# A change to a kernel

A Trainium2 kernel in Tile for eight cores. Each change is traced through the code before it is run; then its result is given, and at the end why.

## The inputs

From the reference program:

~~~python
kernel_name = 'mk_seq_postln_d1_jaxref_r4_25c299'
_drawn_inputs = setup_float32
def setup_float32(seed: int=0):
    np.random.seed(seed)
    _w = jnp.asarray
    def _L0_attn_setup():
        import jax, jax.numpy as jnp
        import numpy as np
        EPS = 1.1920929e-07
        NUM_HEADS = 16
        SOFTCAP = 50.0
        def rms_norm(x):
            return x * jax.lax.rsqrt(jnp.mean(x * x, axis=-1, keepdims=True) + EPS)
        key = jax.random.key(0)
        ks = jax.random.split(key, 5)
        B, S, D = (2, 512, 256)
        x = jax.random.normal(ks[0], (B, S, D), dtype=jnp.float32)
        w_q = jax.random.normal(ks[1], (D, D), dtype=jnp.float32) * 0.02
        w_k = jax.random.normal(ks[2], (D, D), dtype=jnp.float32) * 0.02
        w_v = jax.random.normal(ks[3], (D, D), dtype=jnp.float32) * 0.02
        w_o = jax.random.normal(ks[4], (D, D), dtype=jnp.float32) * 0.02
        return {'x': x, 'w_q': w_q, 'w_k': w_k, 'w_v': w_v, 'w_o': w_o}
    _L0_attn_in = _L0_attn_setup()
    def _L0_ffn_setup():
        import jax, jax.numpy as jnp
        import numpy as np
        EMB = 256
        FF = 4 * EMB
        def _ternary(w):
            scale = jnp.maximum(jnp.mean(jnp.abs(w)), 1e-08)
            w_t = jnp.clip(jnp.round(w / scale), -1.0, 1.0)
            return w + jax.lax.stop_gradient(w_t - w)
        key = jax.random.key(0)
        kx, k1, k2, kb1, kb2 = jax.random.split(key, 5)
        x = jax.random.normal(kx, (4, 512, EMB), dtype=jnp.float32)
        lim1 = 1.0 / np.sqrt(EMB)
        lim2 = 1.0 / np.sqrt(FF)
        W1 = jax.random.uniform(k1, (FF, EMB), jnp.float32, -lim1, lim1)
        b1 = jax.random.uniform(kb1, (FF,), jnp.float32, -lim1, lim1)
        W2 = jax.random.uniform(k2, (EMB, FF), jnp.float32, -lim2, lim2)
        b2 = jax.random.uniform(kb2, (EMB,), jnp.float32, -lim2, lim2)
        return {'x': x, 'W1': W1, 'b1': b1, 'W2': W2, 'b2': b2}
    _L0_ffn_in = _L0_ffn_setup()
    _d = {'L0_attn_x': _L0_attn_in['x'], 'L0_attn_w_q': _L0_attn_in['w_q'], 'L0_attn_w_k': _L0_attn_in['w_k'], 'L0_attn_w_v': _L0_attn_in['w_v'], 'L0_attn_w_o': _L0_attn_in['w_o'], 'L0_ffn_W1': _L0_ffn_in['W1'], 'L0_ffn_b1': _L0_ffn_in['b1'], 'L0_ffn_W2': _L0_ffn_in['W2'], 'L0_ffn_b2': _L0_ffn_in['b2']}
    _x0 = _d['L0_attn_x']
    _d['L0_attn_x'] = jax.random.normal(jax.random.fold_in(jax.random.key(0), 1), (4, 1024, 256), dtype=_x0.dtype)
    del _x0
    return _d
def setup_float32(seed=0):
    import zlib
    import numpy as np
    out = dict(_drawn_inputs(seed))
    spreads = {}
    factors = {'L0_attn_w_q': 5.643,
     'L0_attn_w_k': 5.554,
     'L0_attn_w_v': 4.208,
     'L0_attn_w_o': 4.227,
     'L0_ffn_b1': 23.418,
     'L0_ffn_b2': 64.0}
    for name, (base, spread) in spreads.items():
        noise = np.random.default_rng([zlib.crc32(name.encode()), seed]).standard_normal(out[name].shape)
        drawn = base * np.exp(spread * noise) if base else spread * noise
        out[name] = jnp.asarray(drawn.astype(out[name].dtype))
    for name, factor in factors.items():
        out[name] = (out[name] * factor).astype(out[name].dtype)
    return out
def setup_inputs():
    return {k: jnp.asarray(v).astype(jnp.bfloat16) for k, v in setup_float32(0).items()}
~~~

## The kernel

This version passes the check below. Parts that the changes do not touch are left out, as marked.

~~~python
import math
import numpy as np
import ml_dtypes
import concourse.bass as bass
import concourse.tile as tile
from concourse import mybir
from concourse.libnrt import logical_to_physical_core_id, PhysicalAddress
from concourse.replica_groups import get_dma_mask_from_physical
BF = mybir.dt.bfloat16
F32 = mybir.dt.float32
F16 = mybir.dt.float16
ALU = mybir.AluOpType
ACT = mybir.ActivationFunctionType
AX = mybir.AxisListType
S = 1024
D = 256
NQ = 512
EPS_RMS = 1.1920929e-07
EPS_LN = 1e-5
CAP = 50.0
SHIFT = 4.0
LIMIT = 0.0
FF = 1024
ORDER = (0, 1, 2, 3)
def input_shard_spec():
    return {"L0_attn_x": (("core_a", "core_b"), None, None)}
def _consts():
    p = np.arange(128)
    b16 = (p[:, None] // 16 == p[None, :] // 16) / 16.0
    sel = np.zeros((4, 128, 128))
    for j in range(4):
        for i in range(16):
            for e in range(2):
                sel[e, 32 * j + i, 32 * j + 16 * e + i] = 1
                sel[2 + e, 32 * j + 16 + i, 32 * j + 16 * e + i] = 1
    i = np.arange(32)
    seen = [np.concatenate([2 * i[None, :] + r >= (p % 64)[:, None]] + 2 * [64 + 2 * i[None, :] + r >= p[:, None]], axis=1)
            for r in range(2)]
    par = np.zeros((128, 2))
    par[:, 0] = (p // 16) % 2 == 0
    par[:, 1] = (p // 16) % 2 == 1
    b = np.concatenate([b16, *seen, sel[0], sel[1], sel[2], sel[3]], axis=1)
    hide = np.concatenate([-4.0 * (np.arange(256)[None, :] > 2 * p[:, None] + r) for r in range(2)], axis=1)
    return b.astype(ml_dtypes.bfloat16), par.astype(np.float32), hide.astype(ml_dtypes.bfloat16)
def _plan(t):
    full = []
    for c in range(t):
        for j in range(4):
            bank = []
            for i in range(4):
                e, kb = divmod(4 * c + i, 2 * t)
                bank.append((e, kb, 128 * i, 0, 128, False))
            full.append((j, bank))
    diag = []
    for j in range(4):
        bank = [(e, 2 * t, 64 * e, 64, 64, False) for e in range(2)]
        for u in range(2):
            at, q = 128 + 96 * u, 64 * u
            for e in range(2):
                bank.append((e, 2 * t + u, at, q, 32, True))
            for e in range(2):
                bank.append((e, 2 * t + u, at + 32 + 32 * e, q + 32, 32, False))
        diag.append((j, bank))
    groups = [(512, full[i:i + 2]) for i in range(0, len(full), 2)]
    return groups + [(320, diag[0:2]), (320, diag[2:4])]
def kernel(tc, ins, outs):
# ... lines 67 to 70 left out
    par_r = pid % 2
# ... lines 72 to 76 left out
    with ExitStack() as ctx, tc.manual_schedule():
        cst = ctx.enter_context(tc.sbuf_pool(name="cst", bufs=1))
        big = ctx.enter_context(tc.sbuf_pool(name="big", bufs=1))
        wk = ctx.enter_context(tc.sbuf_pool(name="wk", bufs=2))
        ident_t = cst.tile([128, 128], BF, name="ident_t")
        warm = cst.tile([128, 512], BF, name="warm")
        eps_r = cst.tile([128, 1], F32, name="eps_r")
        shift = cst.tile([128, 1], F32, name="shift")
        mhalf = cst.tile([128, 1], F32, name="mhalf")
        junk = cst.tile([128, 1], F32, name="junk")
# ... lines 87 to 91 left out
        ident = ident_t[:]
        c_b = cst.tile([128, 832], BF, name="c_b")
        c_p = cst.tile([128, 2], F32, name="c_p")
        c_h = cst.tile([128, 256], BF, name="c_h")
        b16 = c_b[:, 0:128]
        xb = big.tile([128, 8, D], BF, name="xb")
        xv = x[0].rearrange("(k p) d -> p k d", p=128)
        wq = big.tile([128, 2, D], BF, name="wq")
        wkk = big.tile([128, 2, D], BF, name="wkk")
        wv = big.tile([128, 2, D], BF, name="wv")
        wo = big.tile([128, 2, D], BF, name="wo")
        w1tn = big.tile([128, 2, 2048], BF, name="w1tn")
        w1 = w1tn[:, 0, :].rearrange("p (t d) -> p t d", t=8)
        w2 = big.tile([128, 2, FF], BF, name="w2")
        xq = big.tile([128, 4, D], BF, name="xq")
# ... lines 107 to 119 left out
        b1 = cst.tile([128, FF], BF, name="b1")
        b1c = cst.tile([8, 128], BF, name="b1c")
        b1T = cst.tile([128, 8], F32, name="b1T")
        b2 = cst.tile([128, D], BF, name="b2")
        ones_f = cst.tile([128, 128], F32, name="ones_f")
        ones_r = cst.tile([128, 256], BF, name="ones_r")
        vaug = big.tile([128, 8, 16, 32], BF, name="vaug")
        vlow = big.tile([128, 8, 16, 32], BF, name="vlow")
# ... lines 128 to 137 left out
        recv = [big.tile([128, 8, D], BF, name=f"recv{t}") for t in range(4)]
        cc = ctx.enter_context(tc.collective(
            replica_groups=[list(range(8))], shared_outs=[r[:] for r in recv], sems=4))
        xT = big.tile([128, 2, S], BF, name="xT")
        wqT = big.tile([128, 2, D], BF, name="wqT")
        wkT = big.tile([128, 2, D], BF, name="wkT")
        wvT = big.tile([128, 2, D], BF, name="wvT")
        woT = big.tile([128, 2, D], BF, name="woT")
        kT = big.tile([128, 2, S], BF, name="kT")
        qf = big.tile([128, 2, NQ], BF, name="qf")
        qx = [big.tile([128, 2, NQ], BF, name=f"qx{e}") for e in range(2)]
        kz = big.tile([128, 2, 8, 128], BF, name="kz")
        msk = cst.tile([128, 96], BF, name="msk")
        low = cst.tile([128, 96], F16, name="low")
        with tc.psum_pool(name="pro", bufs=1) as pro, tc.sbuf_pool(name="prow", bufs=3) as prow:
            def bank(dt, cols, tag="bank", bufs=6):
                return pro.tile([128, cols], dt, name=tag, tag=tag, bufs=bufs)
            def transpose_w(w, wT, tag="bank", bufs=6):
                ps = bank(BF, 1024, tag, bufs)
                for t in range(2):
                    for kt in range(2):
                        nc.tensor.transpose(ps[:, kt * 256 + t * 128: kt * 256 + t * 128 + 128],
                                            w[:, t, kt * 128:(kt + 1) * 128], ident)
                nc.vector.tensor_copy(out=wT[:], in_=ps[:, 0:512].rearrange("p (k d) -> p k d", k=2))
            def transpose_x(half):
                for kt in range(2):
                    ps = bank(BF, 1024)
                    for bk in range(4):
                        nc.tensor.transpose(ps[:, bk * 128:(bk + 1) * 128], xb[:, half * 4 + bk, kt * 128:(kt + 1) * 128], ident)
                    nc.vector.tensor_copy(out=xT[:, kt, half * 512:(half + 1) * 512], in_=ps[:, 0:512])
            wps = bank(F32, 512)
            for _ in range(5):
                nc.tensor.matmul(wps[:], warm[:, 0:128], warm[:], start=True, stop=True)
            transpose_w(wkk, wkT)
            transpose_x(0)
            xTq = xT[:].rearrange("p k (i two) -> p k i two", two=2)
            def project(u):
                kind, T, half = u["kind"], u["T"], u["half"]
                ps = u["ps"] = bank(F32, 512, u["tag"], u["bufs"])
                for kt in range(2):
                    if kind == "k":
                        nc.tensor.matmul(ps[:], wkT[:, kt, T * 128:(T + 1) * 128], xT[:, kt, half * 512:(half + 1) * 512],
                                         start=kt == 0, stop=kt == 1)
                if kind == "q":
                    for Tq in range(2):
                        for kt in range(2):
                            rhs = xTq[:, kt, half * 256:(half + 1) * 256, bass.ds(par_r, 1)].rearrange("p i o -> p (i o)")
                            nc.tensor.matmul(ps[:, 256 * Tq:256 * Tq + 256], wqT[:, kt, Tq * 128:(Tq + 1) * 128], rhs,
                                             start=kt == 0, stop=kt == 1)
                u["sq"] = prow.tile([128, 512], BF, name="sq")
                nc.scalar.activation(out=u["sq"][:], in_=ps[:], func=ACT.Square)
            def norm(u):
                kind, T, half, ps = u["kind"], u["T"], u["half"], u["ps"]
                ms = bank(F32, 512, u["tag"], u["bufs"])
                nc.tensor.matmul(ms[:], b16, u["sq"][:], start=True, stop=True)
                rs = prow.tile([128, 512], F32, name="rs")
                nc.scalar.activation(out=rs[:], in_=ms[:], func=ACT.Abs_reciprocal_sqrt, bias=eps_r[:])
                if kind == "k":
                    dst = kT[:, T, half * 512:(half + 1) * 512]
                    nc.vector.tensor_tensor(out=dst, in0=ps[:], in1=rs[:], op=ALU.mult)
                    eng = nc.vector if (T, half) == (0, 0) else nc.gpsimd
                    low = dst.rearrange("p (k c) -> p k c", c=128)[:, :, 0:64]
                    for e in range(2):
                        eng.tensor_scalar(out=kz[:, T, 4 * half:4 * half + 4, 64 * e:64 * e + 64], in0=low,
                                          scalar1=c_p[:, e:e + 1], scalar2=None, op0=ALU.mult)
                else:
                    dst = qf[:, :, half * 256:(half + 1) * 256]
                    nc.vector.tensor_tensor(out=dst, in0=ps[:].rearrange("p (t i) -> p t i", t=2),
                                            in1=rs[:].rearrange("p (t i) -> p t i", t=2), op=ALU.mult)
                    for e in range(2):
                        nc.vector.tensor_scalar(out=qx[e][:, :, half * 256:(half + 1) * 256], in0=dst,
                                                scalar1=c_p[:, e:e + 1], scalar2=None, op0=ALU.mult)
            units = [dict(kind=k, T=T, half=h, tag="bank", bufs=6)
                     for h in range(2) for k, T in (("k", 0), ("k", 1), ("q", 0))]
            units[-1].update(tag="late", bufs=2)
            project(units[0])
            project(units[1])
            transpose_w(wq, wqT)
            transpose_x(1)
            norm(units[0])
            project(units[2])
            norm(units[1])
            project(units[3])
            norm(units[2])
            project(units[4])
            nc.vector.tensor_copy(
                out=msk[:].unsqueeze(1),
                in_=c_b[:, 128:320].rearrange("p (two i) -> p two i", two=2)[:, bass.ds(par_r, 1), :])
            norm(units[3])
            project(units[5])
            norm(units[4])
            transpose_w(wv, wvT)
            norm(units[5])
        psum = ctx.enter_context(tc.psum_pool(name="ps", bufs=1, reuse_waits="tile"))
        w1T = big.tile([128, 2, FF], BF, name="w1T")
        w2T = big.tile([128, 8, D], BF, name="w2T")
        def values(kb2):
            ps = psum.tile([128, 512], F32, name="v", tag="m", bufs=2)
            for u in range(2):
                kb = kb2 * 2 + u
                for kt in range(2):
                    nc.tensor.matmul(ps[:, u * 256:(u + 1) * 256], xT[:, kt, kb * 128:(kb + 1) * 128],
                                     wvT[:, kt, :], start=kt == 0, stop=kt == 1)
            nc.vector.tensor_copy(out=vaug[:, kb2 * 2:kb2 * 2 + 2, :, 0:16],
                                  in_=ps[:].rearrange("p (u h i) -> p u h i", u=2, h=16))
            for e in range(2):
                nc.gpsimd.tensor_copy(
                    out=vlow[64 * e:64 * e + 64, 2 * kb2:2 * kb2 + 2].rearrange("p k (h e) i -> p k h e i", e=2)[:, :, :, e, :],
                    in_=vaug[0:64, 2 * kb2:2 * kb2 + 2].rearrange("p k (h e) i -> p k h e i", e=2)[:, :, :, e, :])
        def wo_weights():
            ps = psum.tile([128, 1024], BF, name="m", tag="m", bufs=2)
            for t in range(2):
                for kt in range(2):
                    nc.tensor.transpose(ps[:, kt * 256 + t * 128: kt * 256 + t * 128 + 128],
                                        wo[:, t, kt * 128:(kt + 1) * 128], ident)
            nc.tensor.transpose(ps[:, 512:520], b1c[:], ident[0:8, 0:8])
            nc.vector.tensor_copy(out=woT[:], in_=ps[:, 0:512].rearrange("p (k d) -> p k d", k=2))
            nc.vector.tensor_copy(out=b1T[:], in_=ps[:, 512:520])
        def ternary(w, tn, nm):
            flat = w.rearrange("p a b -> p (a b)")
            sums = cst.tile([128, 4], F32, name=f"sum{nm}")
            tot = cst.tile([128, 1], F32, name=f"tot{nm}")
            thr = cst.tile([128, 3], F32, name=f"thr{nm}")
            def absolute(pc):
                nc.vector.tensor_reduce(out=sums[:, pc:pc + 1], in_=flat[:, pc * 512:(pc + 1) * 512], axis=AX.X, op=ALU.add,
                                        apply_absolute_value=True)
            def total():
                nc.vector.tensor_reduce(out=tot[:], in_=sums[:], axis=AX.X, op=ALU.add)
            def threshold():
                pt = psum.tile([128, 512], F32, name="m", tag="m", bufs=2)
                nc.tensor.matmul(pt[:, 0:1], ones_f[:], tot[:], start=True, stop=True)
                nc.vector.tensor_scalar(out=thr[:, 0:1], in0=pt[:, 0:1], scalar1=1.0 / (FF * D), scalar2=1e-8, op0=ALU.mult, op1=ALU.max)
                nc.vector.tensor_scalar(out=thr[:, 1:2], in0=thr[:, 0:1], scalar1=0.5, scalar2=None, op0=ALU.mult)
                nc.vector.tensor_scalar(out=thr[:, 2:3], in0=thr[:, 0:1], scalar1=-0.5, scalar2=None, op0=ALU.mult)
            def cut(pc):
                sl = slice(pc * 512, (pc + 1) * 512)
                neg = wk.tile([128, 512], BF, name="neg")
                nc.vector.tensor_scalar(out=neg[:], in0=flat[:, sl], scalar1=thr[:, 2:3], scalar2=None, op0=ALU.is_lt)
                nc.vector.scalar_tensor_tensor(out=tn[:, sl], in0=flat[:, sl], scalar=thr[:, 1:2], in1=neg[:],
                                               op0=ALU.is_gt, op1=ALU.subtract)
            return absolute, total, threshold, cut
        def w1_transpose(t1, kt):
            t1v = t1.rearrange("p (t d) -> p t d", t=8)
            ps = psum.tile([128, 1024], BF, name="m", tag="m", bufs=2)
            for ft in range(8):
                nc.tensor.transpose(ps[:, ft * 128:(ft + 1) * 128], t1v[:, ft, kt * 128:(kt + 1) * 128], ident)
            nc.vector.tensor_copy(out=w1T[:, kt, :], in_=ps[:])
        def w2_transpose(t2, f4):
            t2v = t2.rearrange("p (t f) -> p t f", t=2)
            ps = psum.tile([128, 1024], BF, name="m", tag="m", bufs=2)
            for u in range(4):
                for ot in range(2):
                    nc.tensor.transpose(ps[:, u * 256 + ot * 128:u * 256 + ot * 128 + 128],
                                        t2v[:, ot, (f4 * 4 + u) * 128:(f4 * 4 + u + 1) * 128], ident)
            nc.vector.tensor_copy(out=w2T[:, f4 * 4:(f4 + 1) * 4, :], in_=ps[:].rearrange("p (u d) -> p u d", u=4))
# ... lines 293 to 295 left out
        def make_tile(t):
# ... lines 297 to 303 left out
            c.yT = [big.tile([128, 2, 128], BF, name=f"yT{t}{T}") for T in range(2)]
            c.zT = wk.tile([128, 2, 128], BF, name="zT", bufs=4)
            c.h = wk.tile([128, 8, 128], F32, name="h", bufs=3) if t != ORDER[-1] else None
            c.hT = wk.tile([128, 8, 128], BF, name="hT", bufs=4)
# ... lines 308 to 312 left out
        def scores(g):
            sc = g.sc = psum.tile([128, 2, 512], F32, name="sc", tag="sc", bufs=2)
            for i in range(len(g.banks[0][1])):
                for b, (j, bank) in enumerate(g.banks):
                    e, kb, col, q0, w, shared = bank[i]
                    q0 += 128 * g.c.t
                    if shared and e:
                        continue
                    keys = kz[32 * j:32 * j + 32, g.T, kb, :] if shared else kT[32 * j:32 * j + 32, g.T, kb * 128:(kb + 1) * 128]
                    rhs = qf if shared else qx[e]
                    nc.tensor.matmul(sc[:, b, col:col + w], keys, rhs[32 * j:32 * j + 32, g.T, q0:q0 + w], start=True, stop=True)
        def tanh(g, st):
            if st.th is None:
                st.th = wk.tile([128, 3072], F16, name="th", bufs=3)
            n = g.cols * len(g.banks)
            g.at = st.size
            st.size += n
            nc.scalar.activation(out=st.th[:, g.at:g.at + n].rearrange("p (b w) -> p b w", w=g.cols),
                                 in_=g.sc[:, 0:len(g.banks), 0:g.cols], func=ACT.Tanh, scale=1.0 / (4.0 * CAP))
            if st is steps[-1]:
                v = st.th[:, g.at:g.at + n].rearrange("p (b w) -> p b w", w=g.cols)
                v = v[:, :, 128:320].rearrange("p b (u w) -> p b u w", u=2)
                nc.vector.tensor_tensor(out=v, in0=v, op=ALU.add,
                                        in1=low[:].unsqueeze(1).unsqueeze(1).to_broadcast([128, len(g.banks), 2, 96]))
        def exps(st):
            st.pt = wk.tile([128, 3072], BF, name="pt", bufs=3)
            nc.scalar.activation(out=st.pt[:, 0:st.size], in_=st.th[:, 0:st.size], func=ACT.Exp, scale=CAP, bias=shift[:])
            for g in st.groups:
                g.p = st.pt[:, g.at:g.at + g.cols * len(g.banks)].rearrange("p (b w) -> p b w", w=g.cols)
                if g.cols == 320 and st is not steps[-1]:
                    v = g.p[:, :, 128:320].rearrange("p b (u w) -> p b u w", u=2)
                    nc.vector.tensor_tensor(out=v, in0=v, op=ALU.mult,
                                            in1=msk[:].unsqueeze(1).unsqueeze(1).to_broadcast([128, len(g.banks), 2, 96]))
        def pairs(groups):
            out = []
            for g in groups:
                if out and len(out[-1]) == 1 and out[-1][0].T == g.T and out[-1][0].c is g.c and out[-1][0].cols == g.cols \
                        and not {j for j, _ in out[-1][0].banks} & {j for j, _ in g.banks}:
                    out[-1].append(g)
                else:
                    out.append([g])
            return out
        def pv(groups):
            for pair in pairs(groups):
                c, T = pair[0].c, pair[0].T
                if c.acc[T] is None:
                    c.acc[T] = psum.tile([128, 2, 256], F32, name="acc", tag="acc", bufs=2)
                acc = c.acc[T]
                for i in range(len(pair[0].banks[0][1])):
                    for g, b, j, bank in [(g, b, j, bank) for g in pair for b, (j, bank) in enumerate(g.banks)]:
                        e, kb, col, q0, w, shared = bank[i]
                        h = 8 * T + 2 * j + e
                        c.left[T] -= 1
                        first = (T, j) not in c.seen
                        c.seen.add((T, j))
                        val = vlow if shared else vaug
                        nc.tensor.matmul(acc[32 * j:32 * j + 32, e, q0:q0 + w], val[:, kb, h, :],
                                         g.p[:, b, col:col + w], start=first, stop=c.left[T] < 4,
                                         skip_group_check=True)
                if c.left[T] == 0:
                    ev = c.evs[T] = wk.tile([128, 2, 128], BF, name="ev", bufs=3)
                    nc.vector.tensor_copy(out=ev[:], in_=acc[:, :, 0:128])
                    if c.t != ORDER[-1] or T == 0:
                        push(on_pe, 2, normalize, c, T)
        def normalize(c, T):
            ev = c.evs[T]
            yl = psum.tile([128, 2, 128], F32, name="m", tag="m", bufs=2)
            for k in (1, 0):
                for e in range(2):
                    nc.tensor.matmul(yl[:, k, :], selv[:, 2 * k + e, :], ev[:, e, :], start=e == 0, stop=e == 1)
            rl = wk.tile([128, 128], F32, name="rl")
            nc.vector.reciprocal(out=rl[:], in_=yl[:, 1, :])
            nc.vector.tensor_tensor(out=c.yT[T][:, 0, :], in0=yl[:, 0, :], in1=rl[:], op=ALU.mult)
            if T == 1:
                push(on_pe, 2, attn_out, c)
        unsafe = []
        drm = ctx.enter_context(tc.tile_pool(name="drm", bufs=1, space=bass.MemoryType.DRAM))
        flag = cst.tile([1, 1], mybir.dt.int32, name="flag")
        DECIDERS = [mybir.EngineType.PE, mybir.EngineType.Pool]
        def check():
            sq = big.tile([128, 2, S], mybir.dt.int16, name="sq")
            for i, src in enumerate((kT[:, 0, :], kT[:, 1, :], qf[:].rearrange("p a b -> p (a b)"))):
                nc.gpsimd.tensor_tensor(out=sq[:, min(i, 1), :].bitcast(BF), in0=src, in1=src, op=ALU.mult)
                if i:
                    nc.gpsimd.tensor_tensor(out=sq[:, 0, :], in0=sq[:, 0, :], in1=sq[:, 1, :], op=ALU.max)
            n = S // 2
            while n:
                nc.gpsimd.tensor_tensor(out=sq[:, 0, 0:n], in0=sq[:, 0, 0:n], in1=sq[:, 0, n:2 * n], op=ALU.max)
                n //= 2
            most = cst.tile([1, 1], F32, name="most")
            nc.gpsimd.tensor_reduce(out=most[:], in_=sq[:, 0, 0:1].bitcast(BF), axis=AX.C, op=ALU.max)
            nc.gpsimd.tensor_scalar(out=flag[:], in0=most[:], scalar1=LIMIT, scalar2=None, op0=ALU.is_gt)
            push(on_pe, 14, decide)
        def decide():
            unsafe.append(nc.values_load(flag[0:1, 0:1], engines=DECIDERS, min_val=0, max_val=1))
            for arm in tc.Switch({mybir.EngineType.Pool: unsafe[0]}, 2):
                if arm:
                    exact()
        def exact():
            pool = nc.gpsimd
            qd = drm.tile([D, NQ], BF, name="qd")
            kd = drm.tile([D, S], BF, name="kd")
            vd = drm.tile([16, S, 16], BF, name="vd")
            yd = drm.tile([128, D], BF, name="yd")
            num = big.tile([128, 2], F32, name="num")
            kv = xb[:].rearrange("p a b -> p (a b)")
            prod = w1tn[:].rearrange("p a b -> p (a b)").bitcast(F32)
            qb = big.tile([128, 16], BF, name="qb")
            u = big.tile([128, S], F32, name="ue")
            w = big.tile([128, 256], F32, name="we")
            y = big.tile([128, 16], F32, name="y16")
            ye = big.tile([128, D], BF, name="ye")
            yt = big.tile([128, 128], BF, name="yt")
            pool.memset(num[:, 0:1], math.e)
            pool.memset(num[:, 1:2], -1.0)
            pool.dma_start(out=qd[:].rearrange("(T p) i -> p T i", p=128), in_=qf[:])
            pool.dma_start(out=kd[:].rearrange("(T p) i -> p T i", p=128), in_=kT[:])
            for kb in range(8):
                pool.dma_start(out=vd[:, kb * 128:(kb + 1) * 128, :].rearrange("h p d -> p h d"), in_=vaug[:, kb, :, 0:16])
            def fold(buf, n, op):
                while n > 1:
                    n //= 2
                    op(buf[:, 0:n], buf[:, n:2 * n])
            def add(a, b):
                pool.tensor_tensor(out=a, in0=a, in1=b, op=ALU.add)
            def larger(a, b):
                pool.tensor_tensor(out=a, in0=a, in1=b, op=ALU.subtract)
                pool.tensor_scalar(out=a, in0=a, scalar1=0.0, scalar2=None, op0=ALU.max)
                add(a, b)
            def power(buf):
                pool.tensor_tensor(out=buf, in0=num[:, 0:1].to_broadcast([128, 128]), in1=buf, op=ALU.pow)
            for c in tiles:
                for h in range(16):
                    pool.dma_start(out=qb[:], in_=qd[16 * h:16 * h + 16, 128 * c.t:128 * c.t + 128].rearrange("d i -> i d"))
                    blocks = [u[:, 128 * b:128 * b + 128] for b in range(2 * c.t + 2)]
                    for b, ub in enumerate(blocks):
                        kb = kv.rearrange("p (d k) -> p d k", d=16)
                        pd = prod.rearrange("p (d k) -> p d k", d=16)
                        pool.dma_start(out=kb, in_=kd[16 * h:16 * h + 16, 128 * b:128 * b + 128].unsqueeze(0).to_broadcast([128, 16, 128]))
                        pool.tensor_tensor(out=pd, in0=kb, in1=qb[:].unsqueeze(2).to_broadcast([128, 16, 128]), op=ALU.mult)
                        fold(pd, 16, add)
                        pool.tensor_scalar(out=ub, in0=pd[:, 0], scalar1=2.0 / (4.0 * CAP), scalar2=None, op0=ALU.mult)
                        power(ub)
                        pool.tensor_scalar(out=ub, in0=ub, scalar1=1.0, scalar2=None, op0=ALU.add)
                        pool.tensor_tensor(out=ub, in0=ub, in1=num[:, 1:2].to_broadcast([128, 128]), op=ALU.pow)
                        pool.tensor_scalar(out=ub, in0=ub, scalar1=-2.0, scalar2=1.0, op0=ALU.mult, op1=ALU.add)
                    pool.tensor_tensor(out=u[:, 256 * c.t:256 * c.t + 256], in0=u[:, 256 * c.t:256 * c.t + 256], in1=c_h[:], op=ALU.add)
                    top, den = w[:, 0:128], w[:, 128:256]
                    pool.tensor_copy(out=top, in_=blocks[0])
# ... lines 462 to 488 left out
        def moments(src):
            st = wk.tile([128, 6], F32, name="st", bufs=4)
            nc.vector.bn_stats(out=st[:], in_=src)
            return st
        def spread(st):
            mv = wk.tile([128, 2], F32, name="mv", bufs=4)
            ve = wk.tile([128, 1], F32, name="ve", bufs=4)
            rstd = wk.tile([128, 1], F32, name="rstd", bufs=4)
            nc.vector.bn_aggr(out=mv[:], in_=st[:])
            nc.vector.tensor_scalar(out=ve[:], in0=mv[:, 1:2], scalar1=EPS_LN, scalar2=None, op0=ALU.add)
            nc.gpsimd.tensor_tensor(out=rstd[:], in0=ve[:], in1=mhalf[:], op=ALU.pow)
            return mv, rstd
        def project_out(c, halves):
            if 0 in halves:
                c.wops = psum.tile([128, 512], F32, name="m", tag="m", bufs=2)
            for J in halves:
                nc.tensor.matmul(c.wops[:, 0:256], c.yT[J][:, bass.ds(unsafe[0], 1), :].rearrange("p o q -> p (o q)"), woT[:, J, :],
                                 start=J == 0, stop=J == 1)
        def attn_out(c):
            project_out(c, (0, 1) if c is not cz else (1,))
            wops = c.wops
            c.r = wk.tile([128, 256], F32, name="r", bufs=3)
            nc.vector.tensor_tensor(out=c.r[:], in0=wops[:, 0:256], in1=xq[:, c.t, :], op=ALU.add)
            c.st = moments(c.r[:])
            if c is not cz:
                c.st = spread(c.st)
                push(on_dve, 1, normed_rows, c)
        def normed_rows(c):
            mv, rstd = c.st
            c.zb = wk.tile([128, 256], BF, name="zb", bufs=3)
            nc.vector.tensor_scalar(out=c.zb[:], in0=c.r[:], scalar1=mv[:, 0:1], scalar2=rstd[:], op0=ALU.subtract, op1=ALU.mult)
            c.z = wk.tile([128, 256], F32, name="z", bufs=4)
            if c is not cz:
                nc.gpsimd.tensor_scalar(out=c.z[:], in0=c.r[:], scalar1=mv[:, 0:1], scalar2=rstd[:], op0=ALU.subtract, op1=ALU.mult)
            push(on_pe, 1, turned_rows, c)
        def turned_rows(c):
            tp = psum.tile([128, 1024], BF, name="m", tag="m", bufs=2)
            for kt in range(2):
                nc.tensor.transpose(tp[:, kt * 128:(kt + 1) * 128], c.zb[:, kt * 128:(kt + 1) * 128], ident)
            nc.vector.tensor_copy(out=c.zT[:], in_=tp[:, 0:256].rearrange("p (k q) -> p k q", k=2))
            if c is not cz:
                nc.gpsimd.tensor_tensor(out=c.z[:], in0=c.z[:], in1=b2[:], op=ALU.add)
                push(on_pe, 1, hidden, c, 0)
                push(on_pe, 2, hidden, c, 4)
        def bias(hp, f):
            for u in range(2):
                nc.tensor.matmul(hp[:, u, :], b1[:, (f + u) * 128:(f + u + 1) * 128], ones_r[:, 0:128], start=u == 0, stop=False,
                                 skip_group_check=True)
        def up(hp, c, f, biased=False):
            for u in range(2 if biased else 4):
                for kt in range(2):
                    nc.tensor.matmul(hp[:, u, :], w1T[:, kt, (f + u) * 128:(f + u + 1) * 128], c.zT[:, kt, :],
                                     start=kt == 0 and not biased, stop=kt == 1, skip_group_check=biased)
        def hidden(c, f):
            hp = psum.tile([128, 4, 128], F32, name="m", tag="m", bufs=2)
            up(hp, c, f)
            nc.vector.tensor_tensor(out=c.h[:, f:f + 4, :], in0=hp[:], in1=b1T[:, f:f + 4].unsqueeze(2).to_broadcast([128, 4, 128]),
                                    op=ALU.add)
        def down(fp, c, f, biased=False):
            for ft in range(f, f + 4):
                nc.tensor.matmul(fp, c.hT[:, ft, :], w2T[:, ft, :], start=ft == 0 and not biased, stop=ft == 7)
        def residual(fp, c):
            c.r2 = wk.tile([128, 256], F32, name="r2", bufs=4)
            nc.vector.tensor_tensor(out=c.r2[:], in0=fp, in1=c.z[:], op=ALU.add)
        def result(c):
            mv, rstd = c.scale
            c.ob = big.tile([128, D], BF, name=f"ob{c.t}")
            nc.vector.tensor_scalar(out=c.ob[:], in0=c.r2[:], scalar1=mv[:, 0:1], scalar2=rstd[:], op0=ALU.subtract, op1=ALU.mult)
        def ship(cs):
            for arm in tc.SwitchCoreId([mybir.EngineType.Pool, mybir.EngineType.SP], n=256):
                rank = arm.logical % 8
                root = logical_to_physical_core_id(arm.logical - rank, arm.node_id_4, trn_type="TRN2")
                pa = PhysicalAddress.from_phys(root, node_id=arm.node_id_4)
                mask = get_dma_mask_from_physical(int(arm) % 128, root)
                use = [e for e in range(16) if mask >> e & 1][:8]
                for c in cs if rank else ():
                    cc.remote_dma(recv[c.t][:, rank, :], c.ob[:], remote_sem=cc.sems[c.t], pid=pa.pnc,
                                  routing_id=pa.rid, dma_engine_mask=sum(1 << e for e in use))
                if rank == 0:
                    if ca in cs:
                        cc.wait_entry_barrier(synchronizes=[r[:] for r in recv])
                    for c in cs:
                        nc.gpsimd.tensor_copy(out=recv[c.t][:, 0, :], in_=c.ob[:])
                        cc.wait_inc(cc.sems[c.t], 56, acquire=[recv[c.t][:]])
                        ov = out[:, 256 * c.t:256 * (c.t + 1), :].rearrange("b (p two) d -> p b (two d)", two=2)
                        rv = recv[c.t][:].rearrange("p (b two) d -> p b (two d)", two=2)
                        nc.sync.dma_start(out=ov, in_=rv)
        slots = [0]
        on_pe, on_dve = [], []
        def push(queue, delay, f, *a):
            queue.append((slots[0] + delay, f, a))
        def slot():
            slots[0] += 1
            for queue in (on_dve, on_pe):
                for i, (ready, f, a) in enumerate(queue):
                    if ready <= slots[0] and (f is not hidden or weights_done) and (f is not attn_out or unsafe) \
                            and (f is not decide or weights_done):
                        del queue[i]
                        f(*a)
                        break
        weights_done = []
        def weight_chain(w, tn, nm, transposes, then):
            absolute, total, threshold, cut = ternary(w, tn, nm)
            def sums(pc):
                absolute(pc)
                if pc < 3:
                    push(on_dve, 1, sums, pc + 1)
                else:
                    total()
                    push(on_pe, 1, limit)
            def limit():
                threshold()
                push(on_dve, 1, cuts, 0)
            def cuts(pc):
                cut(pc)
                if pc < 3:
                    push(on_dve, 1, cuts, pc + 1)
                else:
                    push(on_pe, 1, turn, 0)
            def turn(k):
                transposes(tn, k)
                if k == 0:
                    push(on_pe, 1, turn, 1)
                else:
                    then()
            push(on_dve, 1, sums, 0)
        for kb2 in range(1, 4):
            push(on_pe, 4 * kb2 - 3, values, kb2)
        push(on_pe, 2, check)
        push(on_pe, 2, wo_weights)
        tn2 = big.tile([128, 2048], BF, name="tn2")
        weight_chain(w1, w1tn[:, 1, :], "1", w1_transpose, lambda: (
            weights_done.append(1), weight_chain(w2[:], tn2[:], "2", w2_transpose, lambda: None)))
        tiles = [make_tile(t) for t in ORDER]
        groups = []
        for c in tiles:
            for T in range(2):
                for cols, banks in c.plan:
                    g = Group()
                    g.c, g.T, g.cols, g.banks = c, T, cols, banks
                    groups.append(g)
        steps = []
        for i, g in enumerate(groups):
            n = g.cols * len(g.banks)
            if i in (0, 2, len(groups) - 2) or steps[-1].cols + n > 3072:
                st = Step()
                st.groups, st.cols, st.size, st.th = [], 0, 0, None
                steps.append(st)
            steps[-1].groups.append(g)
            steps[-1].cols += n
        nc.gpsimd.tensor_scalar(out=low[:], in0=msk[:], scalar1=4.0, scalar2=-4.0, op0=ALU.mult, op1=ALU.add)
        todo = list(groups[2:])
        def advance(st, before):
            n = len(st.groups)
            before = pairs(before)
            for i, g in enumerate(st.groups):
                tanh(g, st)
                if todo:
                    scores(todo.pop(0))
                for pair in before[i * len(before) // n:(i + 1) * len(before) // n]:
                    pv(pair)
                slot()
        scores(groups[0])
        scores(groups[1])
        values(0)
        for g in steps[0].groups:
            tanh(g, steps[0])
            scores(todo.pop(0))
        ca, cb, cd, cz = tiles
        for k, st in enumerate(steps):
            before = steps[k - 1].groups if k else []
            if k + 1 < len(steps):
                advance(steps[k + 1], before)
            else:
                while on_pe or on_dve:
                    slot()
                hp = [psum.tile([128, 2, 128], F32, name=f"hp{f}", tag=tag, bufs=2) for f, tag in ((0, "sc"), (1, "acc"))]
                fpa = psum.tile([128, 256], F32, name="fpa", tag="sc", bufs=2)
                for f in range(2):
                    bias(hp[f][:], 2 * f)
                wps = psum.tile([128, 512], F32, name="wps", tag="m", bufs=2)
                for _ in range(4):
                    nc.tensor.matmul(wps[:], warm[:, 0:128], warm[:], start=True, stop=True)
                pv(before)
            exps(st)
# ... lines 674 to 678 left out
        hp.append(psum.tile([128, 4, 128], F32, name="hp2", tag="acc", bufs=2))
        for _ in range(2):
            nc.tensor.matmul(hp[2][:].rearrange("p a b -> p (a b)"), warm[:, 0:128], warm[:], start=True, stop=True)
        bias(hp[2][:], 4)
        down(fpa[:], ca, 0)
# ... lines 684 to 688 left out
        fpb = psum.tile([128, 256], F32, name="fpb", tag="m", bufs=2)
        down(fpb[:], cb, 0)
        down(fpb[:], cb, 4)
        fpd = psum.tile([128, 256], F32, name="fpd", tag="sc", bufs=2)
# ... lines 693 to 695 left out
        off = wk.tile([128, 1], F32, name="off")
# ... lines 697 to 711 left out
        fpz = psum.tile([128, 256], F32, name="fpz", tag="m", bufs=2)
        nc.tensor.matmul(fpz[:], ident, b2[:], start=True, stop=False)
        hp.append(psum.tile([128, 2, 128], F32, name="hp3", tag="m", bufs=2))
# ... lines 715 to 726 left out
~~~

## The check

Each version is built for the chip and then run in the instruction-level simulator with its race detector on. The run must end, and the outputs must be finite and agree with the reference within bounds. A version can fail by a data race, a semaphore race, a deadlock, NaN or inf, wrong values, a read of memory that it has not written, or a refusal by the build. The simulator fills memory that was never written with NaN and refuses most reads of bytes that still belong to an earlier tile. Tile gives a tile its slot at its first write; tiles of one tag take their slots in the order in which the code first writes them, while other ready work may be reordered; a deadlock over slots is found when the kernel is built. The race detector takes semaphore waits and drains, with what follows from them, as order. Queue order serves between TensorE's matmuls and transposes, except in the row-tile case below; on another engine it does not order a compute instruction's write after an earlier compute instruction's read, whatever the distance. It also counts as data races, when nothing orders them, two engines on one PSUM bank and 32-partition quadrant, reads included; two matmuls from different row tiles of one tiling mode into one bank and quadrant; and two Pool instructions in which different Q7 cores both read or both write the same 16 partitions, the cores being counted from each operand's start partition. A wait on an engine's compute instruction covers its earlier compute instructions. Most reads of SBUF or PSUM bytes last written under another tensor's name are refused, padding included.

## Change 1, to the kernel above

~~~diff
--- before.py
+++ after.py
@@ -19,7 +19,7 @@
 EPS_LN = 1e-5
 CAP = 50.0
 SHIFT = 4.0
-LIMIT = 0.0
+LIMIT = 18.0
 FF = 1024
 ORDER = (0, 1, 2, 3)
 def input_shard_spec():
@@ -195,10 +195,9 @@
                 if kind == "k":
                     dst = kT[:, T, half * 512:(half + 1) * 512]
                     nc.vector.tensor_tensor(out=dst, in0=ps[:], in1=rs[:], op=ALU.mult)
-                    eng = nc.vector if (T, half) == (0, 0) else nc.gpsimd
                     low = dst.rearrange("p (k c) -> p k c", c=128)[:, :, 0:64]
                     for e in range(2):
-                        eng.tensor_scalar(out=kz[:, T, 4 * half:4 * half + 4, 64 * e:64 * e + 64], in0=low,
+                        nc.vector.tensor_scalar(out=kz[:, T, 4 * half:4 * half + 4, 64 * e:64 * e + 64], in0=low,
                                           scalar1=c_p[:, e:e + 1], scalar2=None, op0=ALU.mult)
                 else:
                     dst = qf[:, :, half * 256:(half + 1) * 256]
@@ -207,28 +206,100 @@
                     for e in range(2):
                         nc.vector.tensor_scalar(out=qx[e][:, :, half * 256:(half + 1) * 256], in0=dst,
                                                 scalar1=c_p[:, e:e + 1], scalar2=None, op0=ALU.mult)
-            units = [dict(kind=k, T=T, half=h, tag="bank", bufs=6)
-                     for h in range(2) for k, T in (("k", 0), ("k", 1), ("q", 0))]
-            units[-1].update(tag="late", bufs=2)
+            units = [dict(kind=k, T=T, half=0, tag="bank", bufs=6) for k, T in (("k", 0), ("k", 1), ("q", 0))]
             project(units[0])
             project(units[1])
             transpose_w(wq, wqT)
-            transpose_x(1)
             norm(units[0])
             project(units[2])
             norm(units[1])
-            project(units[3])
             norm(units[2])
-            project(units[4])
             nc.vector.tensor_copy(
                 out=msk[:].unsqueeze(1),
                 in_=c_b[:, 128:320].rearrange("p (two i) -> p two i", two=2)[:, bass.ds(par_r, 1), :])
-            norm(units[3])
-            project(units[5])
-            norm(units[4])
-            transpose_w(wv, wvT)
-            norm(units[5])
         psum = ctx.enter_context(tc.psum_pool(name="ps", bufs=1, reuse_waits="tile"))
+        def turn_wv():
+            ps = psum.tile([128, 1024], BF, name="m", tag="m", bufs=2)
+            for t in range(2):
+                for kt in range(2):
+                    nc.tensor.transpose(ps[:, kt * 256 + t * 128: kt * 256 + t * 128 + 128],
+                                        wv[:, t, kt * 128:(kt + 1) * 128], ident)
+            nc.vector.tensor_copy(out=wvT[:], in_=ps[:, 0:512].rearrange("p (k d) -> p k d", k=2))
+        def turn_x():
+            ps = psum.tile([128, 1024], BF, name="m", tag="m", bufs=2)
+            for kt in range(2):
+                for bk in range(4):
+                    nc.tensor.transpose(ps[:, kt * 512 + bk * 128:kt * 512 + bk * 128 + 128],
+                                        xb[:, 4 + bk, kt * 128:(kt + 1) * 128], ident)
+            nc.vector.tensor_copy(out=xT[:, :, 512:1024], in_=ps[:].rearrange("p (k c) -> p k c", k=2))
+        spare = big.tile([128, S], F32, name="spare")
+        sq = big.tile([128, 2, S], mybir.dt.int16, name="sq")
+        roots = sq[:].bitcast(F32).rearrange("p a b -> p (a b)")
+        late = [dict(kind="q", T=0, rs=roots[:, 0:512]), dict(kind="k", T=0, rs=roots[:, 512:1024]),
+                dict(kind="k", T=1, rs=spare[:, 512:1024])]
+        ident_f = cst.tile([128, 128], F32, name="ident_f")
+        nc.gpsimd.tensor_copy(out=ident_f[:], in_=ident)
+        def late_project(u):
+            ps = psum.tile([128, 512], F32, name="m", tag="m", bufs=2)
+            if u["kind"] == "k":
+                for kt in range(2):
+                    nc.tensor.matmul(ps[:], wkT[:, kt, u["T"] * 128:u["T"] * 128 + 128], xT[:, kt, 512:1024],
+                                     start=kt == 0, stop=kt == 1)
+            else:
+                for T in range(2):
+                    for kt in range(2):
+                        rhs = xTq[:, kt, 256:512, bass.ds(par_r, 1)].rearrange("p i o -> p (i o)")
+                        nc.tensor.matmul(ps[:, 256 * T:256 * T + 256], wqT[:, kt, T * 128:T * 128 + 128], rhs,
+                                         start=kt == 0, stop=kt == 1)
+            raw = u["raw"] = wk.tile([128, 512], F32, name="raw", bufs=2) if u["T"] == 0 else spare[:, 0:512]
+            nc.vector.tensor_copy(out=raw[:], in_=ps[:])
+            u["sq"] = wk.tile([128, 512], BF, name="lsq", bufs=3)
+            nc.gpsimd.tensor_tensor(out=u["sq"][:], in0=raw[:], in1=raw[:], op=ALU.mult)
+            if u is late[-1]:
+                push(urgent, 2, late_roots)
+        def late_roots():
+            ms = psum.tile([128, 512], F32, name="m", tag="m", bufs=2)
+            for i, u in enumerate(late):
+                for b in range(4):
+                    at = 32 * i + 8 * b
+                    nc.tensor.matmul(ms[:, at:at + 8], u["sq"][:, 128 * b:128 * b + 128], b16.rearrange("p (h i) -> p h i", i=16)[:, :, 0],
+                                     start=True, stop=True)
+            ops = nc.vector
+            half, y, t = [wk.tile([128, 96], F32, name=f"root{i}", bufs=1) for i in range(3)]
+            I32 = mybir.dt.int32
+            ops.tensor_scalar(out=half[:], in0=ms[:, 0:96], scalar1=EPS_RMS, scalar2=None, op0=ALU.add)
+            ops.tensor_scalar(out=t[:].bitcast(I32), in0=half[:].bitcast(I32), scalar1=1, scalar2=None, op0=ALU.logical_shift_right)
+            ops.tensor_scalar(out=y[:].bitcast(I32), in0=t[:].bitcast(I32), scalar1=-1, scalar2=0x5F3759DF, op0=ALU.mult, op1=ALU.add)
+            ops.tensor_scalar(out=half[:], in0=half[:], scalar1=-0.5, scalar2=None, op0=ALU.mult)
+            for _ in range(3):
+                ops.tensor_tensor(out=t[:], in0=half[:], in1=y[:], op=ALU.mult)
+                ops.tensor_tensor(out=t[:], in0=t[:], in1=y[:], op=ALU.mult)
+                ops.scalar_tensor_tensor(out=y[:], in0=t[:], scalar=1.5, in1=y[:], op0=ALU.add, op1=ALU.mult)
+            for i, u in enumerate(late):
+                ops.tensor_copy(out=u["rs"].rearrange("p (h i) -> p h i", i=16),
+                                in_=y[:, 32 * i:32 * i + 32].unsqueeze(2).to_broadcast([128, 32, 16]))
+                push(urgent, 1 + i, late_norm, u)
+        def late_norm(u):
+            T, raw = u["T"], u["raw"]
+            rs = psum.tile([128, 512], F32, name="m", tag="m", bufs=2)
+            for b in range(4):
+                nc.tensor.matmul(rs[:, 128 * b:128 * b + 128], u["rs"][:, 128 * b:128 * b + 128], ident_f[:], start=True, stop=True)
+            if u["kind"] == "k":
+                dst = kT[:, T, 512:1024]
+                nc.vector.tensor_tensor(out=dst, in0=raw[:], in1=rs[:], op=ALU.mult)
+                low = dst.rearrange("p (k c) -> p k c", c=128)[:, :, 0:64]
+                for e in range(2):
+                    nc.vector.tensor_scalar(out=kz[:, T, 4:8, 64 * e:64 * e + 64], in0=low,
+                                            scalar1=c_p[:, e:e + 1], scalar2=None, op0=ALU.mult)
+                if T == 1:
+                    push(on_pe, 1, check)
+            else:
+                dst = qf[:, :, 256:512]
+                nc.vector.tensor_tensor(out=dst, in0=raw[:].rearrange("p (t i) -> p t i", t=2),
+                                        in1=rs[:].rearrange("p (t i) -> p t i", t=2), op=ALU.mult)
+                for e in range(2):
+                    nc.vector.tensor_scalar(out=qx[e][:, :, 256:512], in0=dst,
+                                            scalar1=c_p[:, e:e + 1], scalar2=None, op0=ALU.mult)
         w1T = big.tile([128, 2, FF], BF, name="w1T")
         w2T = big.tile([128, 8, D], BF, name="w2T")
         def values(kb2):
@@ -390,7 +461,6 @@
         flag = cst.tile([1, 1], mybir.dt.int32, name="flag")
         DECIDERS = [mybir.EngineType.PE, mybir.EngineType.Pool]
         def check():
-            sq = big.tile([128, 2, S], mybir.dt.int16, name="sq")
             for i, src in enumerate((kT[:, 0, :], kT[:, 1, :], qf[:].rearrange("p a b -> p (a b)"))):
                 nc.gpsimd.tensor_tensor(out=sq[:, min(i, 1), :].bitcast(BF), in0=src, in1=src, op=ALU.mult)
                 if i:
@@ -418,7 +488,7 @@
             kv = xb[:].rearrange("p a b -> p (a b)")
             prod = w1tn[:].rearrange("p a b -> p (a b)").bitcast(F32)
             qb = big.tile([128, 16], BF, name="qb")
-            u = big.tile([128, S], F32, name="ue")
+            u = spare
             w = big.tile([128, 256], F32, name="we")
             y = big.tile([128, 16], F32, name="y16")
             ye = big.tile([128, D], BF, name="ye")
@@ -574,12 +644,12 @@
                         rv = recv[c.t][:].rearrange("p (b two) d -> p b (two d)", two=2)
                         nc.sync.dma_start(out=ov, in_=rv)
         slots = [0]
-        on_pe, on_dve = [], []
+        on_pe, on_dve, urgent = [], [], []
         def push(queue, delay, f, *a):
             queue.append((slots[0] + delay, f, a))
         def slot():
             slots[0] += 1
-            for queue in (on_dve, on_pe):
+            for queue in (urgent, on_dve, on_pe):
                 for i, (ready, f, a) in enumerate(queue):
                     if ready <= slots[0] and (f is not hidden or weights_done) and (f is not attn_out or unsafe) \
                             and (f is not decide or weights_done):
@@ -614,7 +684,8 @@
             push(on_dve, 1, sums, 0)
         for kb2 in range(1, 4):
             push(on_pe, 4 * kb2 - 3, values, kb2)
-        push(on_pe, 2, check)
+        for i, u in enumerate(late):
+            push(urgent, 1 + i, late_project, u)
         push(on_pe, 2, wo_weights)
         tn2 = big.tile([128, 2048], BF, name="tn2")
         weight_chain(w1, w1tn[:, 1, :], "1", w1_transpose, lambda: (
@@ -650,6 +721,8 @@
                 slot()
         scores(groups[0])
         scores(groups[1])
+        turn_wv()
+        turn_x()
         values(0)
         for g in steps[0].groups:
             tanh(g, steps[0])
~~~

### Trace

1. Hunks, in order.
- `LIMIT` goes from 0.0 to 18.0, which feeds `flag`.
- `norm` sends all `kz` products to `nc.vector`.
- The prologue keeps only half 0 (three units). It drops `transpose_x(1)`, `transpose_w(wv, wvT)` and tag `late`.
- New `turn_wv`, `turn_x`, `late_project`, `late_roots` and `late_norm` use PSUM tag `m` and SBUF tiles `spare`, `sq`, `raw`, `lsq`, `root0..2` and `ident_f`.
- `check` loses its own `sq`, and `exact` takes `u = spare`.
- A queue `urgent` is served first in `slot`.
- `check` is pushed from `late_norm` instead of at 2.
- `turn_wv()` and `turn_x()` run before `values(0)`.

2. `LIMIT`. `check` takes the largest square of `kT` and `qf`. After RMS over 16 dims each square is at most 16, or about 16.1 in bf16, so `is_gt 18.0` gives 0 and arm 1 is not taken. With 0.0 the flag was 1, so `attn_out` read `yT[..., 1, :]`; now it reads index 0, written by `normalize`. Is that path right? For tile t the `diag` entries take q 64u..64u+31 against the low 64 keys of block 2t+u. Those queries are tokens 128u+2i+r, so they see only the low half. `kz` puts head e's keys in columns 64e..64e+63, and `vlow` carries head e's values in those partitions. `acc` is [128,2,256] fp32, one bank, with `start` only on the first write per (T, j), that is per quadrant; later writes to clear columns overwrite. In the last step `low` adds 4·msk−4, so hidden entries go to exp(−200). The zero rows of `vlow`, the ones of `vaug` and `selv` are in left-out lines. The printed arithmetic is consistent.

3. Prologue. Half 0 gives keys 0..511 (kb 0..3) and queries 0..255 (tiles 0 and 1). `project` for q reads `xTq[:, kt, 0:256, par_r]`, tokens 0..511, written by `transpose_x(0)`. Tile 1 uses kb at most 3 and q0+w at most 256. Nothing there reads an unwritten half.

4. Does any score read the late half before it is written? Groups per tile: 4, 8, 12, 16; indices 0-3, 4-11, 12-23, 24-39. Scores of g0..g3 precede the slots. Then `tanh(g_i)` is followed by `scores(g_{i+2})` and slot i−1. Tile 2 begins with g12, scored after `tanh(g10)`, just before slot 9. `urgent` runs q, k0 and k1 projections at slots 1, 2, 3; `push(urgent, 2, late_roots)` makes roots run at 5; norms run at 6 (q), 7 (k0), 8 (k1). g12 holds c=0, so e=0, kb 0..3, and late q only, ready at 6. Keys 4 and 5 first appear in the diagonal g16, scored before slot 13; T=1's in g22. The writes precede the reads in code order by at least two slots, and Tile adds the waits.

5. `turn_x` writes `xT[:, :, 512:1024]` from eight transposes into a [128,1024] bf16 tile, 2 KiB, one bank. Order kt·512+bk·128 matches `(k c)` with c=512. It precedes `late_project` and `values(2)` (slot 5). `turn_wv` precedes `values(0)`.

6. `late_project`. The copy takes `raw` out of PSUM, then Pool squares SBUF to SBUF, so Pool never touches PSUM. `raw` has 2 buffers for q and k0; k1 uses `spare[:, 0:512]`. `lsq` has 3 buffers for three units. No slot is reused before `late_norm`.

7. `late_roots` layout. `u["sq"][:, 128b:...]` is stationary and column 16h of `b16` is moving, so ms[token, 32i+8b+h] is head h's mean. Twelve matmuls write 96 columns of one bank, each complete alone, so cleared bits do no harm. The broadcast copy writes rs[token, 128b+16h+i], and the product with `ident_f` turns it to [16h+i, token], the layout of `raw`. For q, blocks 0-1 are T=0 and 2-3 T=1, matching `(t i)`.

8. `late_roots` arithmetic. Is the integer trick legal on VectorE? The shift is in raw-bit mode, which the Trainium skill (scalar operands and raw-bit mode) states is exact on the 32-bit lane, with a raw immediate; the builder's encoding of the 1 is not visible. Then −t+0x5F3759DF in fp32 rounds to about 64 units, a tiny seed error. Newton: half = −0.5x, t = half·y·y, y = (t+1.5)·y. Seed error 3.4% becomes about 0.17%, 5e-6, then fp32 level. The values are finite and `EPS_RMS` is added as before.

9. Orders on VectorE in that chain. `half` is overwritten after the shift reads it; the instruction between reads `t`, so its wait covers the shift. Each write of `y` follows a read of `t`, whose producer read the old `y`. The rewrite of `t` in each trip needs the new `y`, whose producer read the old `t`. These chains close the write-after-read pairs.

10. `late_norm`. Does `in0=raw, in1=rs` have two PSUM inputs? No: `raw` is in SBUF and only `rs` in PSUM, as the Trainium skill's PSUM page requires. fp32 matmuls already stand in `ones_f`. Every `m` tile is filled and evacuated inside one function, so two buffers cannot lock each other.

11. Shared bytes. `sq[:].bitcast(F32)` is 1024 fp32 per partition: q in 0..511, k0 in 512..1023. `check` is pushed at slot 8 by the last norm, so all root reads precede its writes, under the same tile `sq`. `spare` holds raw and roots for k1; `exact` writes it later, still as `spare`, and only in an arm not taken.

12. Delay of `decide`. `check` runs at about slot 10, `decide` at about 24, when the W1 chain (sums 1-4, limit 6, cuts 7-10, turns) is done. There are 38 group slots, then `while on_pe or on_dve`. `attn_out` waits for `unsafe`, and `yT` in `big` has a tile for each t and T, so nothing is overwritten. `ev` is consumed by `normalize`, which is not held. `urgent` is empty after 8, so its absence from the drain loop costs nothing. `values(3)` at 9 stands earlier in `on_pe` than `check`.

13. Space. PSUM: `m` 2, `sc` 4, `acc` 2 banks make 8. SBUF growth: raw 4 KiB, lsq 3 KiB, roots 1152 bytes, ident_f 512 bytes; `spare` replaces `ue`, and `sq` is only moved. Printed tiles of `big`, `wk` and `cst` come to roughly 196 KiB against about 208 KiB. The placement of the prologue pool `prow` (9 KiB) is not settled here, so a refusal for space stays possible.

14. Weighing. No fault was followed to a failure. The riskiest new access is g12's read of late `qx`, closed by `push(urgent, 1 + i, late_norm, u)` from slot 5, which puts q at slot 6 before slot 9. Remaining doubts are the SBUF total, the integer immediates and the fast path with its partly unseen set-up. The forecast is a pass.

Verdict before the run: it passes the check (chance of passing: 74 in 100).

### Result

The version passed the check.

## Why change 1 passed

A near version deadlocked:

~~~text
concourse.bass_interp.DeadlockException: Deadlock detected!
Tile raw_481 (needed by I-482, InstTensorCopy from kernel.py::248) is waiting for a slot of tag 'raw' (without tag= or offset=, a tile's tag is its name) of pool 'wk' (bufs=2); all of that tag's slots are held by raw_423, raw_449.
Tile m_556 (needed by I-557, InstMatmult from kernel.py::296) is waiting for a slot of tag 'm' (without tag= or offset=, a tile's tag is its name) of pool 'ps' (bufs=2); all of that tag's slots are held by m_478, v_495.
If the tiles on a line above must be live at the same time, raise bufs= for their tag or give some of them another tag.
[cut]
~~~

From that version to this one (the hunks that bear on the fault; 2 others are left out):

~~~diff
--- before.py
+++ after.py
@@ -233,4 +233,11 @@
                                         xb[:, 4 + bk, kt * 128:(kt + 1) * 128], ident)
             nc.vector.tensor_copy(out=xT[:, :, 512:1024], in_=ps[:].rearrange("p (k c) -> p k c", k=2))
+        spare = big.tile([128, S], F32, name="spare")
+        sq = big.tile([128, 2, S], mybir.dt.int16, name="sq")
+        roots = sq[:].bitcast(F32).rearrange("p a b -> p (a b)")
+        late = [dict(kind="q", T=0, rs=roots[:, 0:512]), dict(kind="k", T=0, rs=roots[:, 512:1024]),
+                dict(kind="k", T=1, rs=spare[:, 512:1024])]
+        ident_f = cst.tile([128, 128], F32, name="ident_f")
+        nc.gpsimd.tensor_copy(out=ident_f[:], in_=ident)
         def late_project(u):
             ps = psum.tile([128, 512], F32, name="m", tag="m", bufs=2)
@@ -245,18 +252,37 @@
                         nc.tensor.matmul(ps[:, 256 * T:256 * T + 256], wqT[:, kt, T * 128:T * 128 + 128], rhs,
                                          start=kt == 0, stop=kt == 1)
-            raw = u["raw"] = wk.tile([128, 512], F32, name="raw", bufs=2)
+            raw = u["raw"] = wk.tile([128, 512], F32, name="raw", bufs=2) if u["T"] == 0 else spare[:, 0:512]
             nc.vector.tensor_copy(out=raw[:], in_=ps[:])
-            sq = u["sq"] = wk.tile([128, 512], BF, name="neg")
-            nc.gpsimd.tensor_tensor(out=sq[:], in0=raw[:], in1=raw[:], op=ALU.mult)
-            push(on_pe, 2, late_square, u)
-        def late_square(u):
+            u["sq"] = wk.tile([128, 512], BF, name="lsq", bufs=3)
+            nc.gpsimd.tensor_tensor(out=u["sq"][:], in0=raw[:], in1=raw[:], op=ALU.mult)
+            if u is late[-1]:
+                push(urgent, 2, late_roots)
+        def late_roots():
             ms = psum.tile([128, 512], F32, name="m", tag="m", bufs=2)
-            nc.tensor.matmul(ms[:], b16, u["sq"][:], start=True, stop=True)
-            rs = u["rs"] = wk.tile([128, 512], F32, name="lrs", bufs=1)
-            nc.vector.tensor_scalar(out=rs[:], in0=ms[:], scalar1=EPS_RMS, scalar2=None, op0=ALU.add)
-            nc.gpsimd.tensor_tensor(out=rs[:], in0=rs[:], in1=mhalf[:].to_broadcast([128, 512]), op=ALU.pow)
-            push(on_dve, 2, late_norm, u)
+            for i, u in enumerate(late):
+                for b in range(4):
+                    at = 32 * i + 8 * b
+                    nc.tensor.matmul(ms[:, at:at + 8], u["sq"][:, 128 * b:128 * b + 128], b16.rearrange("p (h i) -> p h i", i=16)[:, :, 0],
+                                     start=True, stop=True)
+            ops = nc.vector
+            half, y, t = [wk.tile([128, 96], F32, name=f"root{i}", bufs=1) for i in range(3)]
+            I32 = mybir.dt.int32
+            ops.tensor_scalar(out=half[:], in0=ms[:, 0:96], scalar1=EPS_RMS, scalar2=None, op0=ALU.add)
+            ops.tensor_scalar(out=t[:].bitcast(I32), in0=half[:].bitcast(I32), scalar1=1, scalar2=None, op0=ALU.logical_shift_right)
+            ops.tensor_scalar(out=y[:].bitcast(I32), in0=t[:].bitcast(I32), scalar1=-1, scalar2=0x5F3759DF, op0=ALU.mult, op1=ALU.add)
+            ops.tensor_scalar(out=half[:], in0=half[:], scalar1=-0.5, scalar2=None, op0=ALU.mult)
+            for _ in range(3):
+                ops.tensor_tensor(out=t[:], in0=half[:], in1=y[:], op=ALU.mult)
+                ops.tensor_tensor(out=t[:], in0=t[:], in1=y[:], op=ALU.mult)
+                ops.scalar_tensor_tensor(out=y[:], in0=t[:], scalar=1.5, in1=y[:], op0=ALU.add, op1=ALU.mult)
+            for i, u in enumerate(late):
+                ops.tensor_copy(out=u["rs"].rearrange("p (h i) -> p h i", i=16),
+                                in_=y[:, 32 * i:32 * i + 32].unsqueeze(2).to_broadcast([128, 32, 16]))
+                push(urgent, 1 + i, late_norm, u)
         def late_norm(u):
-            T, raw, rs = u["T"], u["raw"], u["rs"]
+            T, raw = u["T"], u["raw"]
+            rs = psum.tile([128, 512], F32, name="m", tag="m", bufs=2)
+            for b in range(4):
+                nc.tensor.matmul(rs[:, 128 * b:128 * b + 128], u["rs"][:, 128 * b:128 * b + 128], ident_f[:], start=True, stop=True)
             if u["kind"] == "k":
                 dst = kT[:, T, 512:1024]
@@ -620,10 +645,10 @@
                         nc.sync.dma_start(out=ov, in_=rv)
         slots = [0]
-        on_pe, on_dve = [], []
+        on_pe, on_dve, urgent = [], [], []
         def push(queue, delay, f, *a):
             queue.append((slots[0] + delay, f, a))
         def slot():
             slots[0] += 1
-            for queue in (on_dve, on_pe):
+            for queue in (urgent, on_dve, on_pe):
                 for i, (ready, f, a) in enumerate(queue):
                     if ready <= slots[0] and (f is not hidden or weights_done) and (f is not attn_out or unsafe) \
@@ -660,7 +685,7 @@
         for kb2 in range(1, 4):
             push(on_pe, 4 * kb2 - 3, values, kb2)
-        for i, (kind, T) in enumerate((("q", 0), ("k", 0), ("k", 1))):
-            push(on_pe, 2 + i, late_project, dict(kind=kind, T=T))
-        push(on_pe, 5, wo_weights)
+        for i, u in enumerate(late):
+            push(urgent, 1 + i, late_project, u)
+        push(on_pe, 2, wo_weights)
         tn2 = big.tile([128, 2048], BF, name="tn2")
         weight_chain(w1, w1tn[:, 1, :], "1", w1_transpose, lambda: (
~~~

The easiest place to break is the third `late_project`. All three projections run before any `late_norm`, and each `raw` is held until its `late_norm` reads it, so three copies are live while tag `raw` has two slots. The line that keeps this right is `raw = u["raw"] = wk.tile([128, 512], F32, name="raw", bufs=2) if u["T"] == 0 else spare[:, 0:512]`: q and k0 take the slots and k1 needs none.

In the near version every projection took a `raw` slot. By its queues the projections ran at slots 2, 3 and 4. `values(2)` followed at 5 and `wo_weights` at 6, and the first `late_square` came at 7 at the earliest, with `late_norm` two slots later. So raw_481 waited for raw_423 or raw_449, whose last readers, in `late_norm`, stand later on VectorE, behind that copy.

The blocked copy kept m_478 full. Likely v_495 is the tile of `values(2)`, whose evacuation stands behind the same copy, and m_556 that of `wo_weights`; TensorE then stopped too. The deciding rule, from the message and the code: a tag's tiles that must be live at the same time, here because `late_norm` stands behind the blocked copy on VectorE, must not exceed its `bufs`. `lsq` with three buffers serves the same end for the squares; whether the near version's two-buffer `neg` would also have failed is not shown, since the message does not name it.

On a chip. No chip run of this version is shown, and a pass in the simulator leaves that open.

The trace in hindsight. The forecast was right. Step 6 decided it: two `raw` buffers for q and k0, `spare` for k1, three `lsq` buffers for three units. Step 10 is false in "Every `m` tile is filled and evacuated inside one function": `project_out` allocates and fills `c.wops`, and `attn_out` reads it. Step 10 also missed that an `m` tile stays held when the copy out of it waits for a `raw` slot. The recounts of groups (40), slots (38) and PSUM banks (8) agree. The pass settles, for this build and simulator, the open doubts of steps 8 and 13: the integer immediates and the SBUF space. Step 2 rested partly on left-out lines.

To carry over. When a chain is split into delayed stages, count how many tiles of each tag are live before the first stage that releases one, and compare with `bufs`. Follow a blocked evacuation into the PSUM tag that it keeps full.
